# Gated delta-rule attention layer followed by a mixture-of-experts feed-forward

A Trainium2 kernel in raw Bass, and a series of changes to it. Each change is traced through the code, then its result is given.

The attention part works through 32 units, one per head and batch row, each passing through the generators `proj`, `gate`, `tree`, `inverse` and `chain`. At Python level `Clock.run` interleaves the generators and so fixes the order in which each engine's queue receives its steps; a loop of `turns - 1` trips over `SETS = 4` units carries the steady state, with the units before and after it emitted straight. Every step has a semaphore preset to `LEAD = 4` units, and `need` turns a step, a count and a distance `back` into a wait on that semaphore. Buffers rotate by unit (`b`, `q4`) or by tree level: `Mb` has two slots chosen by `l % 2`, and the PSUM banks `L` alternate the same way. After the output projection the feed-forward streams the weights of 18 experts through a ring of three slots.

## The inputs

The reference program's inputs, by name, type and shape:

~~~text
L0_attn_hidden_states: float32 [2, 512, 256]
L0_attn_Wq: float32 [2048, 256]
L0_attn_Wk: float32 [2048, 256]
L0_attn_Wv: float32 [2048, 256]
L0_attn_conv_q: float32 [2048, 4]
L0_attn_conv_k: float32 [2048, 4]
L0_attn_conv_v: float32 [2048, 4]
L0_attn_A_log: float32 [16]
L0_attn_dt_bias: float32 [2048]
L0_attn_Wsv: float32 [128, 128]
L0_attn_Wb1: float32 [32, 3]
L0_attn_bb1: float32 [32]
L0_attn_Wb2: float32 [1, 32]
L0_attn_bb2: float32 [1]
L0_attn_Wa1: float32 [32, 3]
L0_attn_ba1: float32 [32]
L0_attn_Wa2: float32 [1, 32]
L0_attn_ba2: float32 [1]
L0_attn_Wg1: float32 [128, 256]
L0_attn_Wg2: float32 [2048, 128]
L0_attn_bg2: float32 [2048]
L0_attn_norm_w: float32 [128]
L0_attn_Wo: float32 [256, 2048]
L0_ffn_gate_w: float32 [16, 256]
L0_ffn_w_gate: float32 [16, 256, 176]
L0_ffn_w_up: float32 [16, 256, 176]
L0_ffn_w_down: float32 [16, 176, 256]
L0_ffn_sw_gate: float32 [256, 352]
L0_ffn_sw_up: float32 [256, 352]
L0_ffn_sw_down: float32 [352, 256]
~~~

## The kernel

This version passes the check below. Parts that the changes do not touch are left out, as marked.

~~~python
from contextlib import ExitStack
import numpy as np
import concourse.bass as bass
from concourse import mybir
F32 = mybir.dt.float32
I32 = mybir.dt.int32
ALU = mybir.AluOpType
ACT = mybir.ActivationFunctionType
AX = mybir.AxisListType
P = 128
B, T, H = 2, 512, 256
NH, DK, CONV, MLP = 16, 128, 4, 32
E, TOPK, INTER = 16, 4, 176
TOK = B * T
TB = TOK // P
KB = H // P
NC = T // P
LEVELS = 7
HALF = P // 2
NEXP = E + 2
IH = INTER // 2
EPS_STAT = 1e-6
EPS_NORM = 1e-5
SETS = 4
NPAR = 15
class Line:
    def __init__(self, sems):
        self.sems, self.n = sems, {k: 0 for k in sems}
    def done(self, eng, ins):
        ins.then_inc(self.sems[eng], 1)
        self.n[eng] += 1
        return eng, self.n[eng]
    def after(self, engine, *marks):
        for eng, n in marks:
            engine.wait_ge(self.sems[eng], n)
class Steps:
    LEAD = 4
    def __init__(self, new_sem, per, engine):
        self.per = per
        self.sem = {name: new_sem(name) for name in per}
        for name, s in self.sem.items():
            engine.sem_inc(s, self.LEAD * per[name])
class Turn:
    def __init__(self, steps, clock, stage, i, c, stride):
        self.steps, self.clock, self.stage, self.i, self.c, self.stride = steps, clock, stage, i, c, stride
        self.n, self.waits = {}, []
    def need(self, engine, step, k=None, back=0):
        self.waits.append((engine, step, self.steps.per[step] if k is None else k, self.c - back))
    def emit_waits(self):
        for engine, step, k, c in self.waits:
            per = self.steps.per[step]
            engine.wait_ge(self.steps.sem[step], self.i * (self.stride * per) + (c + self.steps.LEAD) * per + k)
        self.waits = []
    def done(self, step, ins):
        ins.then_inc(self.steps.sem[step], 1)
        self.n[step] = self.n.get(step, 0) + 1
        self.clock.at[step, self.c, self.n[step]] = self.clock.now
    def close(self, steps):
        for s in steps:
            assert self.n.get(s, 0) == self.steps.per[s], (s, self.n.get(s, 0))
class Clock:
    HOP = 0.2
    def __init__(self):
        self.at, self.free, self.now, self.running = {}, {}, 0.0, {}
    def start(self, turn, eng):
        t = self.free.get(eng, 0.0)
        for _, step, k, c in turn.waits:
            if (step, c, k) in self.at:
                t = max(t, self.at[step, c, k] + self.HOP)
            elif c >= self.running.get(step, c + 1):
                return None
        return t
    def run(self, stages, steps_of):
        self.running = {s: turn.c for turn, _ in stages for s in steps_of[turn.stage]}
        for s, c in self.running.items():
            for k in range(1, 16):
                self.at.pop((s, c, k), None)
        live = [[turn, g, next(g)] for turn, g in stages]
        while live:
            best = None
            for n, (turn, g, (eng, step)) in enumerate(live):
                t = self.start(turn, eng)
                if t is not None and (best is None or t < best[0] - 0.05):
                    best = t, n
            assert best, [(x[0].stage, x[2][1], x[0].waits) for x in live]
            t, n = best
            turn, g, (eng, step) = live[n]
            turn.emit_waits()
            self.now = self.free[eng] = t + LENGTH[step]
            live[n][2] = next(g, None)
            if live[n][2] is None:
                assert not turn.waits
                live.pop(n)
PROJ = dict(pcur=1, pq=1, pk=1, pv=1, tap0=3, taps=9, silu=3, vT=1, vtok=1, vhat=1, vh2=1, eb=1, prod=1, e2=1,
            v2=1, ksq=2, kcol=1, red=2, rt=3)
GATE = dict(pg=1, pow=1, cos=5, sT=1, sTs=1, hid=1, hidS=1, z=1, zs=2, sg=1, bexp=1,
            beta=4, bc0=1, bc1=1, bc2=1, kn=1, kb=1, gx=1, dq=1, dqc=1, dqk=1, rl=1, sp=3, lt=3, ss=1, dec=1, kq=2)
TREE = dict(lvl=LEVELS, putm=LEVELS, put=LEVELS, mkq=LEVELS, msuf=LEVELS, mdec=LEVELS, cd=1, kT=1, kTs=1)
INV = dict(tinit=1, tx=LEVELS, txs=LEVELS, ty=LEVELS, ts=LEVELS, tr=LEVELS, trs=LEVELS)
CHAIN = dict(st_p=NC - 1, st_r=NC, st_u=NC, st_us=NC, st_o=NC, st_os=NC, st_k=NC - 1, st_s=NC - 1,
             o2=1, or2=1, of=3, opow=1, of2=1, on=1, oT=1, fin=1)
STEPS = dict(proj=PROJ, gate=GATE, tree=TREE, inverse=INV, chain=CHAIN)
AHEAD = dict(proj=3, gate=2, tree=1, inverse=1, chain=0)
LENGTH = dict(
    pcur=.1, pq=1.7, pk=1.7, pv=1.7, tap0=.57, taps=.66, silu=.52, vT=.22, vtok=.48, vhat=.85, vh2=.48, eb=.6, prod=.6,
    e2=.52, v2=1.23, ksq=1.23, kcol=.25, red=1.4, rt=.07, pg=.85, pow=4.3, cos=.07, sT=.1, sTs=.16, hid=.85, hidS=1.8,
    z=.15, zs=.07, sg=1.9, bexp=.1, beta=.1, bc0=.85, bc1=.85, bc2=.85, kn=.6, kb=.6, gx=.6, dq=1.23, dqc=.1, dqk=.07,
    rl=.4, sp=.52, lt=.9, ss=.6, dec=.62, kq=.6, lvl=.85, putm=.35, put=.35, mkq=.67, msuf=.75, mdec=.5, cd=.07, kT=.22,
    kTs=.48, tinit=2.5, tx=.43, txs=.33, ty=.43, ts=.33, tr=.22, trs=.48, st_p=.21, st_r=.26, st_u=.21, st_us=.16,
    st_k=.21, st_o=.42, st_s=.26, st_os=.27, o2=1.23, or2=.6, of=.07, opow=1., of2=.07, on=1.23, oT=.22, fin=.66)
def program(nc, a, out):
    with ExitStack() as ctx:
        def sb(name, shape, dt=F32):
            return ctx.enter_context(nc.sbuf_tensor(name, shape, dt))
        def sem(name):
            return ctx.enter_context(nc.semaphore(name))
        te, ve, se, ge, sy = nc.tensor, nc.vector, nc.scalar, nc.gpsimd, nc.sync
        bank = [ctx.enter_context(nc.psum_tensor(f"bank{i}", [P, 512], F32)) for i in range(8)]
        line = Line({k: sem("line_" + k) for k in ("te", "ve", "se", "ge")})
# ... lines 120 to 122 left out
        ident = sb("ident", [P, P])
        lmask = sb("lmask", [P, LEVELS, HALF], I32)
        fmask = sb("fmask", [P, LEVELS, HALF])
        xmask = sb("xmask", [P, LEVELS, HALF])
        expo = sb("expo", [P, 6, NC])
        mhalf = sb("mhalf", [P, TB])
# ... lines 129 to 134 left out
        b2 = sb("b2", [P, 2])
        alog = sb("alog", [P, NH])
        pall = sb("pall", [P, NH, NPAR])
        norm_w = sb("norm_w", [P, 1])
        gate_w = sb("gate_w", [P, KB, E])
# ... lines 140 to 142 left out
        n_const = {s_early: 0, s_const: 0}
        def const(dst, src, eng=sy, s=s_const):
            eng.dma_start(dst, src).then_inc(s, 16)
            n_const[s] += 16
        for n in range(0, TB, 2):
            sy.dma_start(x[:, n:n + 2, :], a["x"][n * P:(n + 2) * P].rearrange("(n p) d -> p n d", p=P))\
                .then_inc(s_x, 16)
        const(mhalf[:, :], a["mhalf"], s=s_early)
# ... lines 151 to 158 left out
        for c in range(NC):
            for m, (w, bias) in enumerate((("Wb1", "bb1"), ("Wa1", "ba1"))):
                const(w1[4 * c:4 * c + 3, c, m * MLP:(m + 1) * MLP], a[w], se)
                const(w1[4 * c + 3:4 * c + 4, c, m * MLP:(m + 1) * MLP], a[bias].rearrange("(o m) -> o m", o=1), se)
# ... lines 163 to 174 left out
        for eng in (te, ve, se, ge):
            eng.wait_ge(s_early, n_const[s_early])
            eng.wait_ge(s_x, 16 * TB // 2)
        REG = NH * TOK + 512
        region = sb("region", [P, REG])
# ... lines 180 to 182 left out
        rstd = sb("rstd", [P, TB])
        def layernorm(ready, free):
            after(te, *free)
            copied = []
            for g in range(0, TB, TB // 2):
                if ready:
                    after(ve, *ready[g // 2:(g + TB // 2) // 2])
                layernorm_blocks(range(g, g + TB // 2), copied)
            return [copied[-1]]
# ... lines 192 to 219 left out
        RING = 3
        s_fw = [sem(f"s_fw{r}") for r in range(RING)]
        def ffn(tag, ready, region, free):
# ... lines 223 to 235 left out
            LEAD = st.LEAD * TB
            base = ffn.loaded
            def load(e, slot):
                sy.dma_start(gu[:, slot, :, :], a["w_gu"][bass.ds(e, 1)].rearrange("o p k i -> p (o k) i"))\
                    .then_inc(s_fw[slot], 16)
                sy.dma_start(wd[0:IH, slot, :, :], a["w_dn"][bass.ds(e, 1)].rearrange("o p k i -> p (o k) i"))\
                    .then_inc(s_fw[slot], 16)
# ... lines 243 to 251 left out
            after(ve, t)
            def step(ins):
                m = done("ve", ins)
                after(ve, m)
                return m
            def wide(v):
                return v[:, :].unsqueeze(2).to_broadcast([P, TB, E])
# ... lines 259 to 287 left out
            def experts(it, last_turn):
                seq = [(r, n) for r in range(RING) for n in range(TB)]
                def cnt(i):
                    return it * (RING * TB) + i + 1 + LEAD
                def wait(eng, s, i):
                    eng.wait_ge(st.sem[s], cnt(i))
                def stage_gu(i):
                    r, n = seq[i]
# ... lines 296 to 298 left out
                    for k in range(KB):
                        t = te.matmul(bank[i % 2][:, 0:2 * INTER], xT[:, k, n * P:(n + 1) * P], gu[:, r, k, :],
                                      start=(k == 0), stop=(k == KB - 1))
                    t.then_inc(st.sem["gu"], 1)
                    wait(se, "gu", i)
                    wait(se, "act", i - 2)
                    se.activation(sg[:, i % 2, :], bank[i % 2][:, 0:INTER], ACT.Silu).then_inc(st.sem["sg"], 1)
                    wait(ve, "sg", i)
                    wait(ve, "tr", i - 2)
                    ve.scalar_tensor_tensor(act[:, i % 2, :], bank[i % 2][:, INTER:2 * INTER],
                                            comb[:, n, bass.ds(it * RING + r, 1)], sg[:, i % 2, :],
                                            ALU.mult, ALU.mult).then_inc(st.sem["act"], 1)
                def stage_tr(i):
                    wait(te, "act", i)
                    wait(te, "trs", i - 2)
                    for k in range(2):
                        t = te.transpose(bank[2 + i % 2][0:IH, k * P:(k + 1) * P], act[:, i % 2, k * IH:(k + 1) * IH],
                                         ident[:, :])
                    t.then_inc(st.sem["tr"], 1)
                    wait(se, "tr", i)
                    wait(se, "dn", i - 2)
                    se.copy(actT[:, i % 2, :, :], bank[2 + i % 2][0:IH, 0:2 * P].rearrange("p (k t) -> p k t", k=2))\
                        .then_inc(st.sem["trs"], 1)
                def stage_dn(i):
                    r, n = seq[i]
                    wait(te, "trs", i)
                    for k in range(2):
                        t = te.matmul(bank[4 + n // 2][:, (n % 2) * H:(n % 2 + 1) * H], actT[:, i % 2, k, :],
                                      wd[0:IH, r, k, :], start=False, stop=False, skip_group_check=True)
                    t.then_inc(st.sem["dn"], 1)
                last = len(seq)
                for i in range(last + 2):
# ... lines 331 to 334 left out
                    if i >= 2:
                        stage_dn(i - 2)
                        r, n = seq[i - 2]
                        if n == TB - 1:
                            if not last_turn:
                                sy.wait_ge(st.sem["dn"], cnt(i - 2))
                                load(it * RING + (r + RING), r)
            turns = NEXP // RING
# ... lines 343 to 345 left out
            ffn.loaded = base + NEXP // RING * 32
            ve.wait_ge(st.sem["dn"], NEXP * TB + LEAD)
            marks = []
            for q in range(4):
# ... lines 350 to 356 left out
        for eng in (te, ve, se, ge):
            eng.wait_ge(s_const, n_const[s_const])
        m = done("se", se.activation(alog[:, :], alog[:, :], ACT.Exp))
        after(ve, m)
# ... lines 361 to 369 left out
        for q in range(4):
            after(sy, m_fin[q])
            sy.dma_start(out[2 * q * P:2 * (q + 1) * P].rearrange("(n p) d -> p n d", p=P),
                         x[:, 2 * q:2 * q + 2, :]).then_inc(s_out, 16)
        sy.wait_ge(s_out, 16 * 4)
def attention(nc, ctx, sb, sem, a, line, bank, cs, ready):
    te, ve, se, ge, sy = nc.tensor, nc.vector, nc.scalar, nc.gpsimd, nc.sync
    done, after = line.done, line.after
    ident, xT, s_w = cs["ident"], cs["xT"], cs["s_w"]
    F = bank[0:2]
    G = bank[2]
    L = bank[3:5]
    I = bank[5]
    S = bank[6:8]
# ... lines 384 to 410 left out
    KQ = sb("KQ", [P, SETS, 2, T])
    suf = sb("suf", [P, 2, T])
    dec = sb("dec", [P, 2, 2 * T])
    AT = sb("AT", [P, 2, NC, P])
    Mb = sb("Mb", [P, 2, NC, P])
    TT = sb("TT", [P, 2, NC, P])
# ... lines 417 to 419 left out
    X = sb("X", [P, NC, HALF])
    R = sb("R", [P, 2, P])
    U = sb("U", [P, 2, P])
# ... lines 423 to 430 left out
    scale = float(DK) ** -0.5
    def load_head(h):
        sy.dma_start(wqkv[:, :, :, :], a["wqkv"][h]).then_inc(s_w, 16)
    def load_gate(h):
        sy.dma_start(wg2[:, :], a["Wg2T"][h]).then_inc(s_g, 16)
    load_head(0)
    load_gate(0)
# ... lines 438 to 451 left out
    def proj(t, i, c):
# ... lines 453 to 460 left out
        yield ve, "pcur"
        fin("pcur", ve.tensor_scalar(w, cs["pall"][:, bass.ds(h, 1), :].rearrange("p o n -> p (o n)"), 1.0, None,
                                     ALU.mult))
        last = 0
        for p, (j, name, bk) in enumerate(((1, "pk", 0), (2, "pv", 1), (0, "pq", 0))):
            if p == 0:
                need(te, "prod", back=1)
                need(te, "eb", back=1)
                need(te, "vh2", back=1)
            elif p == 1:
                need(te, "rt", back=1)
                need(te, "vtok", back=1)
            else:
                need(te, "taps", 3)
                need(te, "tap0", 1)
# ... lines 476 to 487 left out
            elif j == 1:
# ... lines 489 to 492 left out
                need(se, "gx", back=2)
            else:
                need(se, "vT", back=1)
            yield se, "tap0"
            fin("tap0", se.activation(conv[j], F[bk][:, :], ACT.Copy, scale=w[:, 4 * j + 3:4 * j + 4]))
            for d in range(1, CONV):
                need(ve, "pcur")
                if d == 1:
                    need(ve, "tap0", p + 1)
                else:
                    need(ve, "taps", 3 * p + d - 1)
                yield ve, "taps"
                fin("taps", ve.scalar_tensor_tensor(conv[j][:, d:T], F[bk][:, 0:T - d],
                                                    w[:, 4 * j + 3 - d:4 * j + 4 - d], conv[j][:, d:T],
                                                    ALU.mult, ALU.add))
            need(se, "taps", 3 * p + 3)
            yield se, "silu"
            fin("silu", se.activation(conv[j], conv[j], ACT.Silu))
            if j == 1:
                need(ge, "silu", 1)
                need(ge, "kcol", back=1)
                yield ge, "ksq"
                fin("ksq", ge.tensor_tensor(ksq[:, 0, :], kS, kS, ALU.mult))
            elif j == 2:
                need(te, "silu", 2)
                yield te, "vT"
                for n in range(NC):
                    m = te.transpose(F[1][:, n * P:(n + 1) * P], vS[:, n * P:(n + 1) * P], ident[:, :])
                fin("vT", m)
        vt = vtok[:, q4, :, :].rearrange("p n v -> p (n v)")
        need(se, "vT")
        need(se, "st_r", back=SETS)
        yield se, "vtok"
        fin("vtok", se.copy(vt, F[1][:, :]))
        need(te, "taps", 9)
        need(te, "silu", 1)
        yield te, "vhat"
        for n in range(NC):
            m = te.matmul(F[0][:, n * P:(n + 1) * P], kS[:, n * P:(n + 1) * P], cs["wsv"][:, :], start=True, stop=True)
        fin("vhat", m)
        need(se, "vhat")
        need(se, "red", back=1)
        yield se, "vh2"
        fin("vh2", se.activation(sq[:, 1, :], F[0][:, :], ACT.Square))
        need(ge, "silu", 3)
        need(ge, "kcol", back=1)
        yield ge, "ksq"
        fin("ksq", ge.tensor_tensor(ksq[:, 1, :], qS, qS, ALU.mult))
        need(ve, "vtok")
        need(ve, "vh2")
        need(ve, "e2", back=1)
        yield ve, "eb"
        fin("eb", ve.tensor_tensor(eb[:, :], F[0][:, :], vt, ALU.subtract))
        yield ve, "prod"
        fin("prod", ve.tensor_tensor(sq[:, 3, :], F[0][:, :], vt, ALU.mult))
        need(ge, "vtok")
# ... lines 549 to 574 left out
        need(ve, "pow", back=2)
        yield ve, "rt"
        fin("rt", ve.tensor_scalar(rts[:, b, 0:3, :], red[:, b, 0:3, :], EPS_STAT, None, ALU.add))
        need(ve, "kcol")
        yield ve, "rt"
        fin("rt", ve.tensor_scalar(rts[:, b, 3:5, :].rearrange("p a n -> p (a n)"), F[1][:, 0:2 * NC], EPS_STAT, None,
                                   ALU.add))
        yield ve, "rt"
        fin("rt", ve.tensor_scalar(rts[:, b, 5, :], F[1][:, 0:NC], 1e-24, None, ALU.max))
        t.close(PROJ)
    def gate(t, i, c):
        need, fin = t.need, t.done
        h, b, q4 = i * (SETS // B) + c // B, c % B, c % SETS
        w = pcur[:, b, :]
        qS, kS = cv[0][:, b, :], cv[1][:, b, :]
        tok = slice(b * T, (b + 1) * T)
        need(te, "dqk", back=1)
        need(te, "kb", back=1)
        yield te, "pg"
        te.wait_ge(s_g, h * 16 + 16)
        fin("pg", te.matmul(G[:, :], wg2[:, :], g1[:, tok], start=True, stop=True))
        need(se, "pg")
        need(se, "pcur")
        yield se, "sg"
        fin("sg", se.activation(cs["o_all"][:, bass.ds(h, 1), tok].rearrange("p o t -> p (o t)"), G[:, :],
                                ACT.Sigmoid, bias=w[:, 13:14]))
        need(ge, "rt")
        need(ge, "bc0", back=1)
        need(ge, "beta", back=1)
        yield ge, "pow"
        fin("pow", ge.tensor_tensor(rt[:, :, :], rts[:, b, :, :], cs["expo"][:, :, :], ALU.pow))
        need(ve, "pow")
        yield ve, "cos"
        fin("cos", ve.tensor_tensor(cosb[:, 0, :], rt[:, 1, :], rt[:, 2, :], ALU.mult))
        need(ve, "cos", 1)
        yield ve, "cos"
        fin("cos", ve.tensor_scalar(cosb[:, 0, :], cosb[:, 0, :], EPS_STAT, None, ALU.add))
        need(ve, "cos", 2)
        yield ve, "cos"
        fin("cos", ve.reciprocal(cosb[:, 1, :], cosb[:, 0, :]))
        need(ve, "cos", 3)
        yield ve, "cos"
        fin("cos", ve.scalar_tensor_tensor(cosb[:, 0, :], red[:, b, 3, :], -1.0, cosb[:, 1, :], ALU.mult, ALU.mult))
        ve.tensor_copy(s_in[:, b, :, 0], rt[:, 0, :])
        need(ve, "cos", 4)
        yield ve, "cos"
        fin("cos", ve.tensor_scalar(s_in[:, b, :, 2], cosb[:, 0, :], 1.0, None, ALU.add))
        need(te, "cos")
        need(te, "sg")
# ... lines 624 to 650 left out
        yield ve, "zs"
        fin("zs", ve.tensor_scalar(bz[:, :], z[:, :, 0], -87.0, None, ALU.max))
        need(se, "zs")
        yield se, "bexp"
        fin("bexp", se.activation(bz[:, :], bz[:, :], ACT.Exp, scale=-1.0))
        need(ve, "bexp")
        yield ve, "beta"
        fin("beta", ve.tensor_scalar(bz[:, :], bz[:, :], 1.0, None, ALU.add))
        need(ve, "of2", back=SETS)
        ve.tensor_scalar(rq[:, q4, :], rt[:, 4, :], scale, None, ALU.mult)
        need(ve, "bc1", back=1)
        need(ve, "st_r", back=SETS)
        need(ve, "zs")
        yield ve, "beta"
# ... lines 665 to 671 left out
        def along(src):
            for n in range(NC):
                m = te.matmul(G[:, n * P:(n + 1) * P], src[:, n:n + 1].to_broadcast([P, P]), ident[:, :],
                              start=True, stop=True)
            return m
# ... lines 677 to 745 left out
        need(ve, "dqc")
        need(ve, "st_os", back=SETS)
        yield ve, "dqk"
        fin("dqk", ve.tensor_copy(dqk[:, q4, :], G[:, 0:NC]))
# ... lines 750 to 756 left out
    def tree(t, i, c):
        need, fin = t.need, t.done
        b, q4 = c % B, c % SETS
        kq, sf = KQ[:, q4, :, :], suf[:, b, :]
        src, off = 0, T
        for l in range(LEVELS):
            s = 1 << l
            nb = HALF // s
            if l == 0:
                need(te, "kq")
                need(te, "kn")
                need(te, "kTs", back=1)
                need(te, "put", back=1)
                need(te, "putm", back=1)
            else:
                need(te, "mkq", l)
                need(te, "msuf", l)
                if l >= 2:
                    need(te, "put", l - 1)
                    need(te, "putm", l - 1)
            yield te, "lvl"
            for n in range(NC):
                right = kq[:, :, n * P:(n + 1) * P].rearrange("p q (m two r) -> p q m two r", two=2, r=s)[:, :, :, 1, :]
                dst = L[l % 2][:, n * P:(n + 1) * P].rearrange("p (q m r) -> p q m r", q=2, r=s)
                m = te.matmul(dst, sf[:, n * P:(n + 1) * P], right, start=True, stop=True)
            fin("lvl", m)
            M = NC * nb
            d = dec[:, b, src:src + 2 * M].rearrange("p (m two) -> p m two", two=2)
            need(ve, "lvl", l + 1)
            if l:
                need(ve, "mdec", l)
                need(ve, "mkq", l)
                need(ve, "put", l)
            else:
                need(ve, "st_o", back=2)
            yield ve, "mkq"
            kr = kq.rearrange("p q (m two r) -> p q m two r", two=2, r=s)[:, :, :, 1, :]
            dl = d[:, :, 0:1].rearrange("p m o -> p (m o)").unsqueeze(2).to_broadcast([P, M, s])
            for q in range(2):
                i = ve.tensor_tensor(kr[:, q, :, :], kr[:, q, :, :], dl, ALU.mult)
            fin("mkq", i)
            sleft = sf.rearrange("p (m two r) -> p m two r", two=2, r=s)[:, :, 0, :]
            need(ge, "lvl", l + 1)
            need(ge, "dq")
            if l:
                need(ge, "mdec", l)
                need(ge, "msuf", l)
            else:
                need(ge, "dec")
            yield ge, "mdec"
            fin("mdec", ge.tensor_tensor(dec[:, b, off:off + M], d[:, :, 0], d[:, :, 1], ALU.mult))
            yield ge, "msuf"
            fin("msuf", ge.tensor_tensor(sleft, sleft, d[:, :, 1].unsqueeze(2).to_broadcast([P, M, s]), ALU.mult))
            src, off = off, off + M
            both = L[l % 2][:, :].rearrange("p (n q m r) -> p n q m r", n=NC, q=2, r=s)
            need(ve, "tx", *((l - 1,) if l >= 2 else (LEVELS - l, 1)))
            yield ve, "putm"
            fin("putm", ve.tensor_tensor(
                Mb[:, l % 2, :, :].rearrange("p n (m two r) -> p n m two r", two=2, r=s)[:, :, :, 1, :],
                both[:, :, 0, :, :],
                cs["fmask"][:, l, :].rearrange("p (m r) -> p m r", r=s).unsqueeze(1).to_broadcast([P, NC, nb, s]),
                ALU.mult))
            yield ve, "put"
            fin("put", ve.copy_predicated(
                AT[:, b, :, :].rearrange("p n (m two r) -> p n m two r", two=2, r=s)[:, :, :, 1, :],
                cs["lmask"][:, l, :].rearrange("p (m r) -> p m r", r=s).unsqueeze(1).to_broadcast([P, NC, nb, s]),
                both[:, :, 1, :, :]))
        need(ve, "mdec")
        need(ve, "st_s", back=2)
        yield ve, "cd"
        fin("cd", ve.tensor_copy(cd[:, b, :], dec[:, b, src:src + NC]))
        need(te, "msuf")
        need(te, "put")
        need(te, "putm")
        yield te, "kT"
        for n in range(NC):
            m = te.transpose(L[0][:, n * P:(n + 1) * P], sf[:, n * P:(n + 1) * P], ident[:, :])
# ... lines 834 to 839 left out
    def inverse(t, i, c):
        need, fin = t.need, t.done
        b = c % B
        TT_ = TT[:, b, :, :]
# ... lines 844 to 849 left out
        fin("tinit", ge.tensor_tensor(TT_, idb, zb, ALU.add))
        for l in range(LEVELS):
            s = 1 << l
            left = Tm[:, :, :].rearrange("p n (m two r) -> p n m two r", two=2, r=s)[:, :, :, 0, :]
            need(te, "putm", l + 1)
            if l == 0:
                need(te, "tinit")
                need(te, "trs", back=1)
            else:
                need(te, "ts", l)
                need(te, "trs", l)
            yield te, "tx"
            x0 = I[:, 0:NC * HALF].rearrange("p (n m r) -> p n m r", n=NC, r=s)
            for n in range(NC):
                m = te.matmul(x0[:, n, :, :], Mb[:, l % 2, n, :], left[:, n, :, :], start=True, stop=True)
            fin("tx", m)
            need(ve, "tx", l + 1)
            if l:
                need(ve, "ty", l)
            else:
                need(ve, "ty", back=1)
            yield ve, "txs"
# ... lines 872 to 899 left out
    def chain(t, i, c):
# ... lines 901 to 903 left out
        for n in range(NC):
# ... lines 905 to 944 left out
            if n < NC - 1:
                need(ve, "st_k", n + 1)
                if n == 0:
                    need(ve, "st_o", back=1)
                    yield ve, "st_s"
                    fin("st_s", ve.tensor_copy(St[:, 1 - r, :], S[0][:, 0:P]))
                else:
                    need(ve, "st_o", n)
                    need(ve, "st_s", n)
# ... lines 954 to 984 left out
        need(ve, "opow")
        need(ve, "on", back=1)
        yield ve, "of2"
        fin("of2", ve.tensor_tensor(of[:, 3, :], of[:, 2, :], rq[:, q4, :], ALU.mult))
        need(ge, "of2")
        need(ge, "oT", back=1)
        yield ge, "on"
        fin("on", ge.tensor_tensor(o2[:, :, :], ot[:, :, :], of[:, 3, :].unsqueeze(2).to_broadcast([P, NC, P]),
                                   ALU.mult))
        need(te, "on")
        need(te, "st_s")
        yield te, "oT"
        for n in range(NC):
            m = te.transpose(S[0][:, n * P:(n + 1) * P], o2[:, n, :], ident[:, :])
        fin("oT", m)
        place = cs["o_all"][:, bass.ds(h, 1), b * T:(b + 1) * T].rearrange("p o t -> p (o t)")
        need(ve, "sg")
        need(ve, "oT")
        yield ve, "fin"
        fin("fin", ve.scalar_tensor_tensor(place, S[0][:, :], cs["norm_w"][:, 0:1], place, ALU.mult, ALU.mult))
        t.close(CHAIN)
    def stages(i, j, units=NH * B):
        live = []
        for f in (inverse, tree, chain, gate, proj):
            c = j + AHEAD[f.__name__]
            if not isinstance(i, int) or 0 <= i * SETS + c < units:
                t = Turn(st, clock, f.__name__, i, c, SETS)
                live.append((t, f(t, i, c)))
        clock.run(live, STEPS)
        for stage, step, load in (("proj", "pq", load_head), ("gate", "pg", load_gate)):
            c = j + AHEAD[stage]
            if c % B == B - 1 and (not isinstance(i, int) or 0 < i * SETS + c < units - 1):
                t = Turn(st, clock, stage, i, c, SETS)
                t.need(sy, step)
                t.emit_waits()
                load(i * (SETS // B) + c // B + 1)
    turns = NH * B // SETS
    for j in range(-max(AHEAD.values()), 0):
        stages(0, j)
    with nc.Fori(0, turns - 1) as i:
        for j in range(SETS):
            stages(i, j)
    for j in range(SETS):
        stages(turns - 1, j)
    units = NH * B + st.LEAD
    wo = [sq[:, :, :].rearrange("p q t -> p (q t)").rearrange("p (h d) -> p h d", d=H),
          KQ[:, 0:2, :, :].rearrange("p b q t -> p (b q t)").rearrange("p (h d) -> p h d", d=H)]
    sy.wait_ge(st.sem["red"], units * PROJ["red"])
    sy.dma_start(wo[0], a["WoT"][:, 0:NH // 2, :]).then_inc(s_w, 16)
    sy.wait_ge(st.sem["st_o"], (units - 2) * CHAIN["st_o"])
    sy.dma_start(wo[1], a["WoT"][:, NH // 2:NH, :]).then_inc(s_w, 16)
    te.wait_ge(s_w, NH * 16 + 32)
    te.wait_ge(st.sem["fin"], units)
    te.wait_ge(st.sem["dqk"], units)
    marks = []
    for n in range(TB):
        for h in range(NH):
            m = te.matmul(bank[n // 2][:, (n % 2) * H:(n % 2 + 1) * H], cs["o_all"][:, h, n * P:(n + 1) * P],
                          wo[h // (NH // 2)][:, h % (NH // 2), :], start=(h == 0), stop=(h == NH - 1))
        if n % 2:
            m = done("te", m)
            after(ve, m)
            rows = cs["x"][:, n - 1:n + 1, :].rearrange("p a d -> p (a d)")
            marks.append(done("ve", ve.tensor_tensor(rows, rows, bank[n // 2][:, :], ALU.add)))
    return marks, m
def constants():
    p, l, m = np.arange(P)[:, None, None], np.arange(LEVELS)[None, :, None], np.arange(HALF)[None, None, :]
    s = 1 << l
    child, block = p // s, m // s
    expo = np.full((P, 6, NC), -0.5, np.float32)
    expo[:, 0:3] = 0.5
    return dict(ident=np.eye(P, dtype=np.float32), lmask=(child == 2 * block).astype(np.int32), fmask=(child == 2 * block).astype(np.float32),
                xmask=-(child == 2 * block + 1).astype(np.float32), expo=expo,
                mhalf=np.full((P, TB), -0.5, np.float32),
                before=np.broadcast_to(np.tri(E, E, -1, dtype=np.float32), (P, E, E)))
def layout(v):
    g = {k.split("_", 2)[2]: np.asarray(x) for k, x in v.items() if k.startswith("L0_attn")}
    f = {k.split("_", 2)[2]: np.asarray(x) for k, x in v.items() if k.startswith("L0_ffn")}
    heads = [g[k].reshape(NH, P, KB, P).transpose(0, 3, 2, 1) for k in ("Wq", "Wk", "Wv")]
    par = [g[k].reshape(NH, P, CONV) for k in ("conv_q", "conv_k", "conv_v")]
    par += [g[k].reshape(NH, P, 1) for k in ("dt_bias", "bg2")]
    rows = dict(x=g["hidden_states"].reshape(TOK, H), wqkv=np.stack(heads, 2),
                Wg2T=g["Wg2"].reshape(NH, P, P).transpose(0, 2, 1),
                par=np.concatenate(par, 2).transpose(1, 0, 2),
                Wg1T=g["Wg1"].reshape(P, KB, P).transpose(2, 1, 0), WsvT=g["Wsv"].T,
                WoT=g["Wo"].reshape(H, NH, P).transpose(2, 1, 0), A_log=g["A_log"], norm_w=g["norm_w"],
                Wb1=g["Wb1"].T, Wa1=g["Wa1"].T, gate_w=f["gate_w"].reshape(E, KB, P).transpose(2, 1, 0))
    rows.update({k: g[k] for k in ("bb1", "ba1", "Wb2", "Wa2", "bb2", "ba2")})
    def up(w):
        return w.reshape(-1, KB, P, INTER).transpose(0, 2, 1, 3)
    def shared(w):
        return w.reshape(H, 2, INTER).transpose(1, 0, 2)
    gate = np.concatenate([up(f["w_gate"]), up(shared(f["sw_gate"]))], 0)
    upw = np.concatenate([up(f["w_up"]), up(shared(f["sw_up"]))], 0)
    rows["w_gu"] = np.concatenate([gate, upw], 3)
    dn = np.concatenate([f["w_down"], f["sw_down"].reshape(2, INTER, H)], 0)
    rows["w_dn"] = dn.reshape(NEXP, 2, IH, H).transpose(0, 2, 1, 3)
    rows.update(constants())
    return {k: np.ascontiguousarray(w) for k, w in rows.items()}
def kernel(**inputs):
    import concourse.bacc as bacc
    from concourse.bass_utils import run_bass_kernel_spmd as run
    nc = bacc.Bacc("TRN2", target_bir_lowering=False, num_devices=1)
    arrays = layout(inputs)
    aps = {k: nc.dram_tensor("in_" + k, w.shape, mybir.dt.from_np(w.dtype), kind="ExternalInput").ap()
           for k, w in arrays.items()}
    out = nc.dram_tensor("out", (TOK, H), F32, kind="ExternalOutput").ap()
    program(nc, aps, out)
    r = run(nc, [{"in_" + k: w for k, w in arrays.items()}], core_ids=[0])
    return r.results[0]["out"].reshape(B, T, H)
~~~

## The check

Each version is built for the chip and then run in the instruction-level simulator with its race detector on. The run must end, and the outputs must be finite and agree with the reference within bounds. A version can fail by a data race (a PSUM bank conflict among them), a semaphore race, a deadlock, NaN or inf, wrong values, a read of memory that it has not written, or a refusal by the build. The simulator fills memory that was never written with NaN and refuses most reads of bytes that still belong to an earlier tile.

## Change 1, to the kernel above

~~~diff
--- before.py
+++ after.py
@@ -65,13 +65,14 @@
     def start(self, turn, eng):
         t = self.free.get(eng, 0.0)
         for _, step, k, c in turn.waits:
-            if (step, c, k) in self.at:
+            if (step, c, k) in self.at and not (c == self.running.get(step) and self.at[step, c, k] < self.begin):
                 t = max(t, self.at[step, c, k] + self.HOP)
             elif c >= self.running.get(step, c + 1):
                 return None
         return t
     def run(self, stages, steps_of):
         self.running = {s: turn.c for turn, _ in stages for s in steps_of[turn.stage]}
+        self.begin = min(self.free.values(), default=0.0)
         for s, c in self.running.items():
             for k in range(1, 16):
                 self.at.pop((s, c, k), None)
@@ -809,7 +810,7 @@
             fin("msuf", ge.tensor_tensor(sleft, sleft, d[:, :, 1].unsqueeze(2).to_broadcast([P, M, s]), ALU.mult))
             src, off = off, off + M
             both = L[l % 2][:, :].rearrange("p (n q m r) -> p n q m r", n=NC, q=2, r=s)
-            need(ve, "tx", *((l - 1,) if l >= 2 else (LEVELS - l, 1)))
+            need(ve, "tx", *((l - 1,) if l >= 2 else (LEVELS - 1 + l, 1)))
             yield ve, "putm"
             fin("putm", ve.tensor_tensor(
                 Mb[:, l % 2, :, :].rearrange("p n (m two r) -> p n m two r", two=2, r=s)[:, :, :, 1, :],
~~~

The change makes `Clock.start` ignore a mark of the running unit dated before the current `run`, and makes `putm` wait for the previous unit's sixth `tx` at `l == 0` and seventh at `l == 1`. Two things are to be checked: whether `self.begin` never hides a mark made in the current `run`, and whether the previous unit's seventh `tx` has read `Mb` slot 0 before `putm` overwrites it.

`run` pops keys 1 to 15 of every running unit, and the largest count is `taps=9`, so a mark found for such a unit was made in the current call. A mark is `t + LENGTH[step]`, with `t` no smaller than its engine's `self.free`. The first call holds only `proj` unit 0, starts at `self.begin` 0.0 and uses all four engines; later `self.begin` is the minimum over those four. Every new mark lies above it, so none is hidden.

Level 6 of `inverse` issues the seventh `tx` and reads `Mb` slot 0; `putm` at `l == 0` awaits six. Before it, Vector's `mkq` has awaited `need(ve, "lvl", l + 1)` of its own unit. `while live` drains each call, and `tree` and `inverse` share `AHEAD` 1, so the previous unit's seventh `tx` precedes this `lvl` on the TensorE queue. The Trainium skill's page "TensorE: Matmul & The Clock Gate" states that matmuls complete in program order, so slot 0 has been read. At `l == 1`, seven covers slot 1's last reader, the sixth `tx`.

Verdict: it passes the check.

Result: the version passed the check.

## Change 2, on top of change 1

~~~diff
--- before.py
+++ after.py
@@ -787,7 +787,6 @@
             if l:
                 need(ve, "mdec", l)
                 need(ve, "mkq", l)
-                need(ve, "put", l)
             else:
                 need(ve, "st_o", back=2)
             yield ve, "mkq"
~~~

The change removes the wait of the Vector engine's `mkq` on the preceding level's `put` in `tree`. Two things are to be checked: whether each `put` is still ordered after completion of the preceding level's `put` wherever their `AT` columns overlap, and whether `mkq` touches no bytes of `KQ` or `dec` that the preceding `put` reads or writes.

`put` at level `l` writes the `AT` columns in the right half of each block of `2 * s`, on all 128 partitions. Level 2 covers columns 4 to 7 of every 8, level 3 columns 8 to 15 of every 16, so they share columns 12 to 15. Before `put` at level 3, `tree` makes Vector await `lvl` 4, `mdec` 3, `mkq` 3 and `tx` 2. `lvl` 4 awaited `need(te, "put", l - 1)`, count 2, which is level 1's; `tx` 2 awaited `putm` 2. The newest Vector step of `tree` that these prove is `mkq` 3, and level 2's `putm` and `put` come after it.

The Trainium skill's page "VectorE: DVE Perf Modes" calls the flush between Vector instructions a start-to-start gap and no data-visibility fence, so queue order does not replace the third `put` count. The two writes of `AT` are unordered.

`mkq` writes `KQ` through `kr` and reads `dec`; the preceding `put` reads `lmask` and a bank of `L` and writes `AT`. Those bytes are disjoint, so the race is between the two `AT` writes, not with `mkq`.

Verdict: it fails with a data race.

Result: the version failed with a data race.

~~~text
RaceCondition: Single-core race (core 0)
WRITE(AT) without proper synchronization with prior op WRITE(AT) which is DVE instruction #326, but this WRITE is only synchronized with DVE instructions through #324.
Prior Instruction I-2333 : DVE CopyPredicated out=[dt.float32@AT_set+4:[[1024, 128], [8, 64], [1, 4]]] in=[dt.int32@lmask_set+128:[[448, 128], [0, 4], [1, 64]], dt.float32@bank3_set+64:[[512, 128], [128, 4], [1, 64]]]  update:S[put]++1
Current Instruction I-2379 : DVE CopyPredicated out=[dt.float32@AT_set+8:[[1024, 128], [16, 32], [1, 8]]] in=[dt.int32@lmask_set+192:[[448, 128], [0, 4], [1, 64]], dt.float32@bank4_set+64:[[512, 128], [128, 4], [1, 64]]]  update:S[put]++1
~~~

## Change 3, to the kernel above

~~~diff
--- before.py
+++ after.py
@@ -71,20 +71,25 @@
                 return None
         return t
     def run(self, stages, steps_of):
-        self.running = {s: turn.c for turn, _ in stages for s in steps_of[turn.stage]}
-        for s, c in self.running.items():
-            for k in range(1, 16):
-                self.at.pop((s, c, k), None)
-        live = [[turn, g, next(g)] for turn, g in stages]
+        self.running = {}
+        live = []
+        def begin(rest):
+            turn, g = rest.pop(0)
+            for s in steps_of[turn.stage]:
+                self.running[s] = turn.c
+                for k in range(steps_of[turn.stage][s] + 1):
+                    self.at.pop((s, turn.c, k), None)
+            return [turn, g, next(g), rest]
+        live = [begin(rest) for rest in stages if rest]
         while live:
             best = None
-            for n, (turn, g, (eng, step)) in enumerate(live):
+            for n, (turn, g, (eng, step), _) in enumerate(live):
                 t = self.start(turn, eng)
                 if t is not None and (best is None or t < best[0] - 0.05):
                     best = t, n
             assert best, [(x[0].stage, x[2][1], x[0].waits) for x in live]
             t, n = best
-            turn, g, (eng, step) = live[n]
+            turn, g, (eng, step), rest = live[n]
             turn.emit_waits()
             self.now = self.free[eng] = t + LENGTH[step]
             live[n][2] = next(g, None)
@@ -524,6 +529,7 @@
         need(se, "st_r", back=SETS)
         yield se, "vtok"
         fin("vtok", se.copy(vt, F[1][:, :]))
+        reload(i, c, "pq", load_head)
         need(te, "taps", 9)
         need(te, "silu", 1)
         yield te, "vhat"
@@ -593,6 +599,7 @@
         yield te, "pg"
         te.wait_ge(s_g, h * 16 + 16)
         fin("pg", te.matmul(G[:, :], wg2[:, :], g1[:, tok], start=True, stop=True))
+        reload(i, c, "pg", load_gate)
         need(se, "pg")
         need(se, "pcur")
         yield se, "sg"
@@ -1003,29 +1010,28 @@
         yield ve, "fin"
         fin("fin", ve.scalar_tensor_tensor(place, S[0][:, :], cs["norm_w"][:, 0:1], place, ALU.mult, ALU.mult))
         t.close(CHAIN)
-    def stages(i, j, units=NH * B):
-        live = []
+    def stages(i, first, last, units=NH * B):
+        rows = []
         for f in (inverse, tree, chain, gate, proj):
-            c = j + AHEAD[f.__name__]
-            if not isinstance(i, int) or 0 <= i * SETS + c < units:
-                t = Turn(st, clock, f.__name__, i, c, SETS)
-                live.append((t, f(t, i, c)))
-        clock.run(live, STEPS)
-        for stage, step, load in (("proj", "pq", load_head), ("gate", "pg", load_gate)):
-            c = j + AHEAD[stage]
-            if c % B == B - 1 and (not isinstance(i, int) or 0 < i * SETS + c < units - 1):
-                t = Turn(st, clock, stage, i, c, SETS)
-                t.need(sy, step)
-                t.emit_waits()
-                load(i * (SETS // B) + c // B + 1)
+            row = []
+            for j in range(first, last):
+                c = j + AHEAD[f.__name__]
+                if not isinstance(i, int) or 0 <= i * SETS + c < units:
+                    t = Turn(st, clock, f.__name__, i, c, SETS)
+                    row.append((t, f(t, i, c)))
+            rows.append(row)
+        clock.run(rows, STEPS)
+    def reload(i, c, step, load):
+        if c % B == B - 1 and (not isinstance(i, int) or i * SETS + c < NH * B - 1):
+            t = Turn(st, clock, "", i, c, SETS)
+            t.need(sy, step)
+            t.emit_waits()
+            load(i * (SETS // B) + c // B + 1)
     turns = NH * B // SETS
-    for j in range(-max(AHEAD.values()), 0):
-        stages(0, j)
+    stages(0, -max(AHEAD.values()), 0)
     with nc.Fori(0, turns - 1) as i:
-        for j in range(SETS):
-            stages(i, j)
-    for j in range(SETS):
-        stages(turns - 1, j)
+        stages(i, 0, SETS)
+    stages(turns - 1, 0, SETS)
     units = NH * B + st.LEAD
     wo = [sq[:, :, :].rearrange("p q t -> p (q t)").rearrange("p (h d) -> p h d", d=H),
           KQ[:, 0:2, :, :].rearrange("p b q t -> p (b q t)").rearrange("p (h d) -> p h d", d=H)]
~~~

The change hands `Clock.run` a row of turns per stage in place of one turn, and issues the weight loads from inside `proj` and `gate` through `reload`. Two things are to be checked: whether `reload` overwrites `wqkv` and `wg2` only after the last `pq` and `pg` that read them, and whether `Clock.run` emits every turn held in each row's `rest`.

`reload` acts on odd `c`, the second of a head's `B = 2` units, and makes `sy` await that unit's `pq` or `pg`. The loop places `"pq"` after `"pk"` and `"pv"`, and the Trainium skill's page "TensorE: Matmul & The Clock Gate" has matmuls complete in program order. A load that is reached overwrites nothing still to be read.

`begin` takes one turn by `rest.pop(0)`, and a finished generator meets `assert not turn.waits` and `live.pop(n)`, with no further `begin`; what `rest` still holds is dropped. Before the loop only unit 0 of `proj`, `gate`, `tree` and `inverse` is emitted, and nothing of `chain`. The first trip emits `proj` 3, `gate` 2, `tree` 1, `inverse` 1 and `chain` 0.

In `tree` 1 TensorE awaits `kq` at (1 + 4) * 2 + 2 = 12 and finds 8 + 2 = 10; only `gate` 2 can add. There, ahead of `kq`, `pg` awaits `dqk` 6 and finds 5, `sg` awaits `pg` 7 against at most 6, Vector's `cos` awaits `pow` 7 against at most 6, and GpSimd's `pow` awaits `rt` 21 against 15 plus 3. A later trip's `pow` lies behind GpSimd's wait and a later trip's `rt` behind Vector's, so neither wait can pass. Whichever engine issues `kq` of `gate` 2, and wherever the engines park before these waits, TensorE's `kq` 12 is not reached: a deadlock.

Verdict: it deadlocks.

Result: the version deadlocked.

~~~text
DeadlockException: Deadlock detected!
simulate(): machine quiescent with 5 timeline(s) still parked — deadlock:
  Core 0: DVE waits for ACT, ACT waits for PE, PE waits for DVE.
  The program has branches, so an instruction said to be still to come may never run.
  Core 0: DVE is stuck at I-2421 (EventSemaphore, just before kernel.py:467): dec (Sem163) is 5 and must be >= 6. ACT I-3487 (Activation, kernel.py:752) would add 1, but comes 86 instructions after I-2504, where ACT is stuck; 1 more instruction would add to it.
  Core 0: ACT is stuck at I-2504 (RegisterAlu, just before kernel.py:940): st_u (Sem183) is 16 and must be >= 17. PE I-2477 (Matmult, kernel.py:933) would add 1, but comes 11 instructions after I-5909, where PE is stuck; 7 more instructions would add to it.
[cut]
~~~
